# A change to a kernel

A Trainium2 kernel in raw Bass. Each change is traced through the code before it is run; then its result is given, and at the end why.

## The inputs

From the reference program:

~~~python
kernel_name = 'mk_flamingo_gated_d4_seqx_r8_32d3bf'
~~~

The reference program's inputs, by name, type and shape:

~~~text
x: float32 [8, 128, 512]
ctx_4096: float32 [8, 128, 512]
mask_BxSxS2_bk0: bool [8, 128, 128]
mask_1x1xSxS2_ff0: float32 [1, 1, 128, 128]
g_xattn: float32 [4]
g_ffn: float32 [4]
L0_xattn_Wq: float32 [512, 512]
L0_xattn_Wk: float32 [512, 128]
L0_xattn_Wv: float32 [512, 128]
L0_xattn_Wo: float32 [512, 512]
L0_ffn_A: float32 [8, 16, 512]
L0_ffn_B: float32 [8, 512, 16]
L0_ffn_Wr: float32 [8, 512]
L0_ffn_br: float32 [8]
L1_xattn_position_bias: float32 [32, 128, 128]
L1_xattn_ln_weight: float32 [512]
L1_xattn_w_q: float32 [4096, 512]
L1_xattn_w_k: float32 [4096, 512]
L1_xattn_w_v: float32 [4096, 512]
L1_xattn_w_out: float32 [512, 4096]
L1_ffn_W_base: float32 [512, 512]
L1_ffn_gate_W: float32 [8, 512]
L1_ffn_A: float32 [8, 8, 512]
L1_ffn_B: float32 [8, 512, 8]
L2_xattn_q_proj_w: float32 [4096, 512]
L2_xattn_k_proj_w: float32 [1024, 512]
L2_xattn_v_proj_w: float32 [1024, 512]
L2_xattn_o_proj_w: float32 [512, 4096]
L2_xattn_q_norm_w: float32 [128]
L2_xattn_k_norm_w: float32 [128]
L2_ffn_gate_w: float32 [1376, 512]
L2_ffn_up_w: float32 [1376, 512]
L2_ffn_down_w: float32 [512, 1376]
L2_ffn_gate_a: float32 [16, 512]
L2_ffn_gate_b: float32 [1376, 16]
L2_ffn_up_a: float32 [16, 512]
L2_ffn_up_b: float32 [1376, 16]
L2_ffn_down_a: float32 [16, 1376]
L2_ffn_down_b: float32 [512, 16]
L3_xattn_Wq: float32 [512, 4096]
L3_xattn_Wk: float32 [512, 512]
L3_xattn_Wv: float32 [512, 512]
L3_xattn_Wo: float32 [4096, 512]
L3_ffn_qweight: int32 [512, 384]
L3_ffn_weight_scale: float32 [512, 1]
L3_ffn_weight_zero_point: float32 [512, 1]
L3_ffn_bias: float32 [512]
~~~

## The kernel

This version passes the check below. Parts that the changes do not touch are left out, as marked.

~~~python
from contextlib import ExitStack
import numpy as np
import concourse.bass as bass
from concourse import mybir
F32 = mybir.dt.float32
F32R = mybir.dt.float32r
I32 = mybir.dt.int32
U8 = mybir.dt.uint8
U32 = mybir.dt.uint32
ALU = mybir.AluOpType
ACT = mybir.ActivationFunctionType
AX_X = mybir.AxisListType.X
P = 128
B = 8
D = 512
KT = D // P
# ... lines 17 to 25 left out
class Attention:
    def __init__(self, name, heads, units, period):
# ... lines 28 to 59 left out
        self.chunk = {c: n for n, c in enumerate(self.order)}
    def count_piece(self, what):
        kind, h, part = what
# ... lines 63 to 67 left out
        if kind in ("q", "k") and part == 1:
            self.order.append((kind, h))
        if kind == "v" and part == B - 1:
            self.order += [("v", h, kt) for kt in range(KT)]
    def prologue(self):
        both, tiles = range(2), range(B)
        norm = [("ln", 0, b) for b in tiles]
        q = [("q", 0, t) for t in both]
        if self.name == "L0":
            self.first = [("v0", 0, t) for t in both] + [("k", 0, t) for t in both] + norm[:5]
            self.first += [q[0]] + norm[5:] + [q[1]]
        if self.name == "L1":
            v = [("v", 0, b) for b in tiles]
            self.first = [("k", 0, t) for t in both] + v[:6] + [norm[0], v[6]] + norm[1:5]
# ... lines 82 to 87 left out
        if self.name == "L3":
            self.first = [("Vc", 0, b) for b in tiles]
            kc = [("Kc", g, t) for g in range(4) for t in both]
            self.first += kc[:3] + [w for b in range(5) for w in (norm[b], kc[3 + b])] + norm[5:]
            self.first += [("Kx", g, t) for g in range(4) for t in both]
# ... lines 93 to 95 left out
        for what in self.first:
            kind, h, part = what
# ... lines 98 to 100 left out
            if kind == "v0" and part == 1:
                self.order.append(("v0", 0))
            if kind in ("K", "V", "Vc") and part == B - 1:
                self.order += [(kind, h, kt) for kt in range(KT)]
            if kind == "Kx" and part == 1:
                self.order.append(("K", h))
            if kind == "Vx" and part == B - 1:
# ... lines 108 to 121 left out
    def pieces(self, i):
        return [(kind, i // self.U + 1, half) for kind, half, kt, n in self.parts(i) if kt + n == KT]
# ... lines 124 to 194 left out
CHUNK_AT = {c: n for n, c in enumerate(STREAM)}
STREAM_LEN = -(-len(STREAM) // RING) * RING
def build(nc, x_in, ctx_t, mask, mask_add, gates, stream, lora_bias, position_bias, ln_weight,
          qk_norm, qweight, q_scale, q_zero, q_bias, out):
    ctx = ExitStack()
    with ctx:
# ... lines 201 to 220 left out
        w_hi = sb("w_hi", [P, RING, D], F32R)
# ... lines 222 to 290 left out
        with ExitStack() as st:
            M2 = {
                "low": sb("low", [P, TOK], F32R, st),
                "sg": sb("sg", [P, 2, HALF], F32, st), "hid": sb("hid", [P, 2, HALF], F32, st),
# ... lines 295 to 299 left out
        J = [bank("proj0"), bank("proj1")]
        S = [bank("score0"), bank("score1")]
# ... lines 302 to 305 left out
        KEY_BANKS = [S[1], J[1], J[0], S[0]]
        def piece_bank(layer, what):
            no = layer.piece[what]
            return KEY_BANKS[no % 4][:, :] if what[0] == "K" else J[no % 2][:, :]
        raw_in = [sem(f"raw_in{k}") for k in range(RAW)]
        w_hi_done = sem("w_hi_done")
# ... lines 312 to 328 left out
        common = "scores turned values proj outp j_out exp pT a_hi top inv probs a_lo x_acc"
# ... lines 330 to 335 left out
        FS = [
            sems("_F0", "proj low l_turned probs s_exp sx s_turned hm h_hi h_lo outp x_acc tiny"),
            sems("_F1", "proj low l_turned probs s_exp sx s_turned hm h_hi h_lo outp x_acc tiny"),
            sems("_F2", "proj low_hi low_lo silu hid h_hi h_lo dl dl_hi dl_lo outp x_acc"),
# ... lines 340 to 345 left out
        RSQRT = 11
# ... lines 347 to 356 left out
        def tokens(b):
            return slice(b * P, (b + 1) * P)
        def half(t):
            return slice(t * HALF, (t + 1) * HALF)
# ... lines 361 to 377 left out
        def _(pool):
# ... lines 379 to 405 left out
            def block_keys(u):
# ... lines 407 to 411 left out
                pool.tensor_tensor(
                    A0["kz"][:, u % 2, :].rearrange("p (e t) -> p e t", e=4),
                    A0["kT"][:, r % 2, tokens(b)].unsqueeze(1).to_broadcast([P, 4, P]),
# ... lines 415 to 435 left out
        def _(pe):
            owed = [0]
            def mm(out_, l, r, start, stop):
                m = pe.matmul(out_, l, r, start=start, stop=stop, skip_group_check=True)
                return m
            def told(m):
                if owed[0]:
                    m.then_inc(w_free, 1)
                    owed[0] -= 1
                return m
            def mm3(out_, l, r, start, stop, last=False):
                for n, (a, b) in enumerate(((1, 0), (0, 1), (0, 0))):
                    m = mm(out_, l[a], r[b], start and n == 0, stop and n == 2)
                    if not (last and n == 2):
                        told(m)
                return m
            def ring(c, cols=slice(0, D)):
                s = c % RING
                return w_hi[:, s, cols], w_lo[:, s, cols]
            def acts(which, kt, cols):
                hi, lo = (xt_hi, xt_lo) if which == "x" else (ct_hi, ct_lo)
                return hi[:, kt, cols], lo[:, kt, cols]
            def by_feature(dst, c, which, t, kts=range(KT), last=False):
                for kt in kts:
                    m = mm3(dst, ring(c, tokens(kt)), acts(which, kt, half(t)),
                            kt == 0, kt == KT - 1, last and kt == kts[-1])
                return m
            def by_token(dst, cs, which, b, last=False):
                for kt in range(KT):
                    m = mm3(dst, acts(which, kt, tokens(b)), ring(cs[kt]),
                            kt == 0, kt == KT - 1, last and kt == KT - 1)
                return m
            def norm_tile(n, b):
# ... lines 469 to 472 left out
                for kt in range(KT):
                    m = pe.transpose(TV[b % 2][:, tokens(kt)], probs[:, b % 2, tokens(kt)], ident[:, :])
# ... lines 475 to 478 left out
            def early(n, no):
                L, s = ATT[n], AS[n]
                kind, h, part = what = L.first[no]
# ... lines 482 to 487 left out
                dst = piece_bank(L, what)
                if kind == "k":
                    pe.wait_ge(w_done, chunk_no(L, (kind, h)) + 1)
                    m = by_feature(dst, chunk_no(L, (kind, h)), "c", part, last=True)
                    owed[0] += part
                else:
                    cs = [chunk_no(L, (kind, h, kt)) for kt in range(KT)]
                    pe.wait_ge(w_done, cs[-1] + 1)
                    m = by_token(dst, cs, "c", part, last=True)
                    if part == B - 1:
                        owed[0] += KT
                m.then_inc(s["proj"], 1)
            def attention(n):
# ... lines 501 to 522 left out
                def dst(what):
                    return piece_bank(L, what)
                def first_piece(what):
                    kind, h, part = what
                    bank_free(lambda i: what, 0, None)
                    which = "x" if kind in ("q", "Kx", "Vx") else "c"
                    if which == "x":
                        wait_norm(2 * n, part + 1 if kind == "Vx" else (part + 1) * (B // 2))
                    if kind in ("K", "V", "v", "Vx"):
                        c = chunks(lambda i: (kind[0], h), 0, None)
                        by_token(dst(what), c, which, part, last=True).then_inc(s["proj"], 1)
                        if part == B - 1:
                            owed[0] += KT
                    else:
                        c = chunk(lambda i: ((kind if kind == "v0" else kind[0]), h), 0, None)
                        if kind == "v0" and part == 0:
                            for kt in range(KT):
                                pe.wait_ge(ctx_hi_done, kt + 1)
                                pe.wait_ge(ctx_done, kt + 1)
                                m = by_feature(dst(what), c, which, part, [kt], last=kt == KT - 1)
                        else:
                            m = by_feature(dst(what), c, which, part, last=True)
                        m.then_inc(s["proj"], 1)
                        if part == 1 and kind != "Kc":
                            owed[0] += 1
                def q_squares(what_f, k, it):
                    pe.wait_ge(s["sq"], at(L, lambda i: L.rstd[what_f(i)], k, it))
                    bank_ = J[(L.piece[what_f(k)] + 1) % 2][:, :]
                    for j in range(4):
                        m = mm(bank_[:, 2 * j:2 * j + 2], buf["sq"][:, tokens(j)], ones[:, :], True, True)
                    m.then_inc(s["qss"], 1)
                def turn_keys(what):
# ... lines 555 to 559 left out
                    for j in range(4):
                        m = pe.transpose(TV[b % 2][:, tokens(j)], probs[:, b % 2, tokens(j)], ident[:, :])
                    m.then_inc(s["k_turned"], 1)
                for what in L.first[L.early:]:
# ... lines 564 to 570 left out
                    if what[0] == "w":
# ... lines 572 to 575 left out
                        for nt in range(KT):
                            m = pe.transpose(S[kt % 2][:, tokens(nt)], M3["wn"][:, nt, tokens(kt)], ident[:, :])
# ... lines 578 to 584 left out
                    if what == ("v0", 0, 1):
                        pe.wait_ge(s["j_out"], 2)
                        for b in range(B):
                            m = pe.transpose(TV[b // 4][:, tokens(b % 4)], buf["vT"][:, tokens(b)], ident[:, :])
                        m.then_inc(s["vt"], 1)
                def scores(k, it):
# ... lines 591 to 598 left out
                    bank_ = S[k % 2]
                    qT = buf["qT"][:, h % 2, :]
                    if n == 0:
                        pe.wait_ge(s["kz"], k + 1)
                        b = L.batches(k)[0]
                        mm(bank_[:, :], qT[:, tokens(b)], buf["kz"][:, k % 2, :], True, True)\
                            .then_inc(s["scores"], 1)
                        return
                    for j, b in enumerate(L.batches(k)):
                        if n == 1:
                            keys = buf["kT"][:, h % 2, tokens(b)]
                        elif n == 2:
                            kv = at(L, lambda i: i // L.U // 4, k, it)
                            keys = buf["kT"][:, kv, tokens(b)] if it is None else \
                                buf["kT"][:, bass.ds(kv, 1), tokens(b)].rearrange("p a k -> p (a k)")
# ... lines 614 to 618 left out
                        m = mm(bank_[:, j * w:(j + 1) * w], qT[:, tokens(b)], keys, True, True)
                        if b != L.batches(k)[-1]:
                            told(m)
                    m.then_inc(s["scores"], 1)
                def turn(k, it):
# ... lines 624 to 626 left out
                    for j in range(4):
                        m = pe.transpose(T[:, tokens(j)], probs[:, k % 2, tokens(j)], ident[:, :])
                        if j < 3:
                            told(m)
                    m.then_inc(s["turned"], 1)
                def values(k, it):
                    pe.wait_ge(s["pT"], at(L, lambda i: i + 1, k, it))
                    if n == 0:
# ... lines 635 to 639 left out
                        for e in range(4):
                            lo = 112 - 16 * (4 * hf + e)
                            m = mm(V[:, tokens(pair % 2)], buf["vz"][:, k % 2, lo:lo + P],
                                   buf["pT"][:, k % 2, tokens(e)], hf == 0 and e == 0, hf == 1 and e == 3)
                            if e < 3:
                                told(m)
# ... lines 646 to 657 left out
                    for j, b in enumerate(L.batches(k)):
                        for kt in range(L.key_tiles):
                            if n == 1:
                                v = buf["v"][:, b, tokens(h % 4)]
# ... lines 662 to 665 left out
                            m = mm(V[:, tokens(j)], v, buf["pT"][:, 0, tokens(j * L.key_tiles + kt)],
                                   kt == 0, kt == L.key_tiles - 1)
                            if not (b == L.batches(k)[-1] and kt == L.key_tiles - 1):
                                told(m)
                    m.then_inc(s["values"], 1)
                def output(k, it, tiles=range(B)):
# ... lines 672 to 675 left out
                    for j, b in enumerate(L.batches(k)):
# ... lines 677 to 681 left out
                        a = buf["a_hi"][:, tokens(j)], buf["a_lo"][:, tokens(j)]
                        mm3(O[no % 2][:, :], a, ring(c), True, True, last=True).then_inc(s["outp"], 1)
                    if k % L.U == L.U - 1 and len(L.batches(k)) - 1 in tiles:
                        owed[0] += 1
                def step(k, it):
# ... lines 687 to 692 left out
                    for no, (kind, hf, kt, kts) in enumerate(L.parts(k)):
# ... lines 694 to 698 left out
                        done = kt + kts == KT
# ... lines 700 to 702 left out
                        m = by_feature(dst(what), c, "x" if kind == "q" else "c", hf,
                                       range(kt, kt + kts), last=done)
                        if done:
                            m.then_inc(s["proj"], 1)
                            if hf == 1:
                                owed[0] += 1
# ... lines 709 to 719 left out
                    for j, what in enumerate(L.value_pieces(k)):
# ... lines 721 to 724 left out
                        by_token(dst(what), c, "c", what[2], last=True).then_inc(s["proj"], 1)
                        if what[2] == B - 1:
                            owed[0] += KT
# ... lines 728 to 735 left out
            def mixture(n):
                s, buf, norm = FS[n], MIX[n], 2 * n + 1
                def piece(no, what, t):
# ... lines 739 to 742 left out
                    by_feature((S + J)[no][:, :], c, "x", t, last=True).then_inc(s["proj"], 1)
                    owed[0] += t
                def turn_weights():
                    pe.wait_ge(s["sx"], 1)
                    for t in range(2):
                        for j in range(4):
                            m = pe.transpose(TV[t][:, tokens(j)], buf["sx"][:, 4 * t + j, :], ident[:, :])
                            if j < 3:
                                told(m)
                        m.then_inc(s["s_turned"], 1)
                for kind, i in NORM_ORDER[n]:
                    if kind == "early":
                        early(n + 1, i)
                    elif kind == "ln":
                        norm_tile(norm, i)
                    else:
                        piece(i, kind, i)
                pe.wait_ge(s["low"], 2)
                for b in range(B):
                    m = pe.transpose(T[:, 8 * b:8 * b + 8], buf["lowT" if n else "lgT"][LOGITS[n], tokens(b)],
                                     ident[LOGITS[n], LOGITS[n]])
                m.then_inc(s["l_turned"], 1)
                if n == 0:
                    for t in range(2):
                        piece(2 + t, "A", t)
                outs = 0
                if n == 1:
                    cs = [f_chunk(1, ("W", kt)) for kt in range(KT)]
                    for b in range(B):
                        if b == DENSE_AHEAD:
                            turn_weights()
                        if b >= 2:
                            pe.wait_ge(s["x_acc"], b - 1)
                        by_token(O[b % 2][:, :], cs, "x", b, last=True).then_inc(s["outp"], 1)
                    owed[0] += KT
                    outs = B
                else:
                    turn_weights()
                c = f_chunk(n, ("B",))
                for b in range(B):
                    pe.wait_ge(s["h_hi"], b // 4 + 1)
                    pe.wait_ge(s["h_lo"], b // 4 + 1)
                    if outs + b >= 2:
                        pe.wait_ge(s["x_acc"], outs + b - 1)
                    h = buf["h_hi"][:, tokens(b)], buf["h_lo"][:, tokens(b)]
                    mm3(O[b % 2][:, :], h, ring(c), True, True, last=True).then_inc(s["outp"], 1)
                owed[0] += 1
            def swiglu():
                s, norm = FS[2], 5
                for kind, i in NORM_ORDER[2]:
                    if kind == "early":
                        early(3, i)
                    elif kind == "ln":
                        norm_tile(norm, i)
                    else:
                        c = f_chunk(2, ("A",))
                        wait_norm(norm, (i + 1) * (B // 2))
                        by_feature(S[i][:, :], c, "x", i, last=True).then_inc(s["proj"], 1)
                        owed[0] += i
                pe.wait_ge(AS[3]["j_out"], ATT[3].early)
                def stacked(dst, weights, low, weights_stand, start, stop):
                    for no, w in enumerate(weights):
                        l, r = (w, low) if weights_stand else (low, w)
                        m = mm(dst, l, r, start and no == 0, stop and no == 1)
# ... lines 807 to 826 stand in the diff
                        pe.wait_ge(s["h_hi"], 2 * j + t + 1)
                        pe.wait_ge(s["h_lo"], 2 * j + t + 1)
                        h = M2["h_hi"][:, j % 2, half(t)], M2["h_lo"][:, j % 2, half(t)]
                        m = mm3(TV[t][:, :], ring(lora, tokens(2)), h, j == 0, last, last)
                        if last:
                            m.then_inc(s["dl"], 1)
                        owed[0] += t
                def down(j, tiles):
                    d = f_chunk(2, ("d", j))
                    for b in tiles:
                        no = j * B + b + 1
                        if no > 2:
                            pe.wait_ge(s["x_acc"], no - 2)
                        h = M2["h_hi"][:, j % 2, tokens(b)], M2["h_lo"][:, j % 2, tokens(b)]
                        mm3(O[b % 2][:, :], h, ring(d), True, True, last=True).then_inc(s["outp"], 1)
# ... lines 842 to 853 stand in the diff
                for b in range(B):
                    pe.wait_ge(s["dl_lo"], b // 4 + 1)
                    pe.wait_ge(s["x_acc"], HIDDEN_TILES * B + b - 1)
                    stacked(O[b % 2][:, :], ring(c), M2["dl"][:, tokens(b)], False, True, True)\
                        .then_inc(s["outp"], 1)
                owed[0] += 1
            def quantised():
                s, norm = FS[3], 7
                for i in range(B + 2):
                    if i < B:
                        norm_tile(norm, i)
                    b = i - 2
                    if b < 0:
                        continue
                    wait_norm(norm, b + 1)
                    if b >= 2:
                        pe.wait_ge(s["x_acc"], b - 1)
                    for kt in range(KT):
                        m = mm3(O[b % 2][:, :], acts("x", kt, tokens(b)),
                                (M3["wT_hi"][:, kt, :], M3["wT_lo"][:, kt, :]),
                                kt == 0, kt == KT - 1, kt == KT - 1)
                    m.then_inc(s["outp"], 1)
            attention(0)
            mixture(0)
            attention(1)
            mixture(1)
            attention(2)
            swiglu()
            attention(3)
            quantised()
        @block.scalar
        def _(act):
            def copy(dst, src, scale=None):
                if scale is None:
                    return act.activation(dst, src, ACT.Copy)
                return act.activation(dst, src, ACT.Copy, scale=scale)
            def norm_hi(n, b):
                act.wait_ge(ln_turned, B * n + b + 1)
                copy(xt_hi[:, :, tokens(b)], TV[b % 2][:, :].rearrange("p (k t) -> p k t", k=KT))\
                    .then_inc(ln_hi, 1)
            def early_out(n, no):
                if no == 2:
                    early_out(n, 0)
                    early_out(n, 1)
                L, s, buf = ATT[n], AS[n], BUF[n]
                kind, h, part = what = L.first[no]
                act.wait_ge(s["proj"], no + 1)
                if kind == "k":
                    dst = buf["kT"][:, 0, half(part)]
                elif kind == "Vc":
                    dst = buf["v"][:, 0, part, :]
                else:
                    dst = buf["v"][:, part, 0:D]
                copy(dst, piece_bank(L, what)).then_inc(s["j_out"], 1)
            def attention(n):
                L, s, buf = ATT[n], AS[n], BUF[n]
                phase_start(act, 2 * n)
                if n == 1:
                    act.dma_start(buf["m8"][:, :, :], mask).then_inc(phase_in["L1"], 16)
# ... lines 913 to 924 left out
                def leave_bank(what_f, k, it):
                    what = what_f(k)
                    kind, h, part = what
                    src = piece_bank(L, what)
                    by_tile = src.rearrange("p (b t) -> p b t", b=4)
                    act.wait_ge(s["proj"], at(L, lambda i: L.piece[what_f(i)], k, it))
# ... lines 931 to 936 left out
                    if kind == "q":
                        dst, scale = buf["qT"][:, h % 2, half(part)], q_scale_
                    elif kind == "k":
                        dst = buf["kT"][:, h % 2, half(part)]
                    elif kind == "v0":
                        dst = buf["vT"][:, half(part)]
                    elif kind == "v":
                        dst = buf["v"][:, part, :]
                    elif kind == "V":
                        dst = buf["v"][:, part, h * D:(h + 1) * D]
                    elif kind in ("Kc", "Kx"):
                        o = 0 if kind == "Kc" else P
                        dst, src = buf["kT"][:, h, 4 * part:4 * part + 4, o:o + P], by_tile
                    else:
                        dst = buf["v"][:, 0 if kind == "Vc" else 1, part, :]
                    copy(dst, src, scale).then_inc(s["j_out"], 1)
                def keys_out(what):
# ... lines 954 to 956 left out
                    act.activation(buf["kT"][:, 4 * g:4 * g + 4, tokens(b)],
                                   TV[b % 2][:, :].rearrange("p (h t) -> p h t", h=4),
                                   ACT.Copy, scale=buf["qk_w"][:, 0:1]).then_inc(s["k_out"], 1)
                for what in L.first[L.early:]:
# ... lines 961 to 963 left out
                    if what[0] == "w":
                        kt = what[2]
                        act.wait_ge(FS[3]["w_turned"], kt + 1)
                        copy(M3["wT_hi"][:, kt, :], S[kt % 2][:, :]).then_inc(FS[3]["wT_hi"], 1)
# ... lines 968 to 987 left out
                def step(k, it):
                    if n:
                        turned_out(k, it)
                    if k < L.NU:
# ... lines 992 to 996 left out
                        src = S[k % 2] if n in (0, 3) else probs[:, k % 2, :]
# ... lines 998 to 1004 left out
                        turned_out(k, it)
                    per = {2: 4 * L.U, 3: 8 * L.U}.get(n, 0)
                    if per and k % per == 1 and k < L.NU:
                        if k > 1:
                            act.wait_ge(s["values"], at(L, lambda i: i - 1, k, it))
                        kv = at(L, lambda i: i // per, k, it)
                        cols = bass.ds(kv * P, P)
                        if n == 2:
                            copy(buf["vc"][:, :, :], buf["v"][:, :, cols]).then_inc(s["vc"], 1)
                        else:
                            copy(buf["vc"][:, :, :, :].rearrange("p a b d -> p (a b) d"),
                                 buf["v"][:, :, :, :].rearrange("p a b d -> p (a b) d")[:, :, cols])\
                                .then_inc(s["vc"], 1)
                    for j in range(len(L.pieces(k))):
                        leave_bank(lambda i, j=j: L.pieces(i)[j], k, it)
                    u = k - L.lag_v
                    if L.has_V(k) and not (n == 0 and u % 2 == 0):
                        act.wait_ge(s["values"], at(L, lambda i: i - L.lag_v + 1, k, it))
                        w = L.nb * P
                        o = u // 2 % 2 * P if n == 0 else 0
                        copy(buf["a_hi"][:, 0:w], V[:, o:o + w]).then_inc(s["a_hi"], 1)
                    for j in range(len(L.value_pieces(k))):
                        leave_bank(lambda i, j=j: L.value_pieces(i)[j], k, it)
                run_steps(act, L, step)
            def mixture(n):
                s, buf, norm = FS[n], MIX[n], 2 * n + 1
                phase_start(act, norm)
                if n == 0:
                    act.dma_start(buf["ex"][:, :], lora_bias).then_inc(phase_in["F0"], 16)
                def low_out(no):
                    act.wait_ge(s["proj"], no + 1)
                    copy(buf["lgT" if n == 0 and no < 2 else "lowT"][:, half(no % 2)], (S + J)[no][:, :]).then_inc(s["low"], 1)
                for kind, i in NORM_ORDER[n]:
                    if kind == "early":
                        early_out(n + 1, i)
                    elif kind == "ln":
                        norm_hi(norm, i)
                    else:
                        low_out(i)
                act.wait_ge(s["probs"], 1)
                act.activation(buf["pr"][:, :, :], buf["pr"][:, :, :], ACT.Exp).then_inc(s["s_exp"], 1)
                if n == 0:
                    low_out(2)
                    low_out(3)
                for t in range(2):
                    act.wait_ge(s["hm"], t + 1)
                    copy(buf["h_hi"][:, half(t)], buf["hm"][:, half(t)]).then_inc(s["h_hi"], 1)
            def swiglu():
                s, norm = FS[2], 5
                phase_start(act, norm)
                for kind, i in NORM_ORDER[2]:
                    if kind == "early":
                        early_out(3, i)
                    elif kind == "ln":
                        norm_hi(norm, i)
                    else:
                        act.wait_ge(s["proj"], i + 1)
                        copy(M2["low"][:, half(i)], S[i][:, :]).then_inc(s["low_hi"], 1)
# ... lines 1063 to 1074 stand in the diff
                for t in range(2):
                    act.wait_ge(s["dl"], t + 1)
                    copy(M2["dl"][:, half(t)], TV[t][:, :]).then_inc(s["dl_hi"], 1)
            def quantised():
                s, norm = FS[3], 7
                for b in range(B):
                    norm_hi(norm, b)
            for kt in range(KT):
                act.dma_start(A0["ctx_raw"][:, kt, :], ctx_t[kt]).then_inc(ctx_in[kt], 16)
            act.dma_start(gate[:, :], gates).then_inc(gate_in, 16)
            for t in range(2):
                tiles = slice(4 * t, 4 * t + 4)
                act.dma_start(x[:, tiles, :], x_in[tiles].rearrange("b p d -> p b d")).then_inc(x_in_s[t], 16)
            for kt in range(KT):
                act.wait_ge(ctx_in[kt], 16)
                copy(ct_hi[:, kt, :], A0["ctx_raw"][:, kt, :]).then_inc(ctx_hi_done, 1)
            act.wait_ge(gate_in, 16)
            act.activation(gate[:, :], gate[:, :], ACT.Tanh).then_inc(gate_done, 1)
            act.wait_ge(ctx_done, KT)
            act.dma_start(A1["pb"][:, :, :], position_bias).then_inc(pb_in, 16)
            attention(0)
            mixture(0)
            attention(1)
            mixture(1)
            attention(2)
            swiglu()
            attention(3)
            quantised()
        @block.vector
        def _(dve):
            def rsqrt_step(j, v, y, t):
                if j == 0:
                    return dve.tensor_scalar(t.bitcast(I32), v.bitcast(I32), 1, None, ALU.logical_shift_right)
                if j == 1:
                    return dve.tensor_scalar(y.bitcast(I32), t.bitcast(I32), -1.0, float(0x5F3759DF),
                                             ALU.mult, ALU.add)
                if j % 3 == 2:
                    return dve.tensor_tensor(t, y, y, ALU.mult)
                if j % 3 == 0:
                    return dve.scalar_tensor_tensor(out=t, in0=t, scalar=-0.5, in1=v, op0=ALU.mult, op1=ALU.mult)
                return dve.scalar_tensor_tensor(out=y, in0=t, scalar=1.5, in1=y, op0=ALU.add, op1=ALU.mult)
            def rsqrt(v, y, t, sem_, base, final):
                for j in range(RSQRT):
                    if j:
                        dve.wait_ge(sem_, base + j)
                    last = final is not None and j == RSQRT - 1
                    rsqrt_step(j, v, y, t).then_inc(final if last else sem_, 1)
                if final is None:
                    dve.wait_ge(sem_, base + RSQRT)
            LN_STEPS = 2 * B + 1 + RSQRT
            def tile_stats(n, b):
                if n == 0:
                    dve.wait_ge(x_in_s[b // 4], 16)
                elif n % 2:
                    L = ATT[n // 2]
                    dve.wait_ge(AS[n // 2]["x_acc"], max(t for (u, tb), t in L.tile.items() if tb == b))
                else:
                    dve.wait_ge(*ADDS[n - 1])
                dve.bn_stats(stats[:, b, :], x[:, b, :]).then_inc(ln_tiny, 1)
# ... lines 1134 to 1137 left out
            def norm_scale(tiles, done):
                dve.wait_ge(ln_tiny, done)
                for b in tiles:
                    dve.bn_aggr(mv[:, b, :], stats[:, b, :]).then_inc(ln_tiny, 1)
                done = done + len(tiles)
                some = slice(tiles[0], tiles[-1] + 1)
                dve.wait_ge(ln_tiny, done)
                dve.tensor_scalar(nt[:, 0, some], mv[:, some, 1], EPS, None, ALU.add).then_inc(ln_tiny, 1)
                dve.wait_ge(ln_tiny, done + 1)
                rsqrt(nt[:, 0, some], rstd[:, some], nt[:, 1, some], ln_tiny, done + 1, None)
# ... lines 1148 to 1152 left out
            def norm_lo(n, b):
                dve.wait_ge(ln_hi, B * n + b + 1)
                dve.tensor_tensor(xt_lo[:, :, tokens(b)], TV[b % 2][:, :].rearrange("p (k t) -> p k t", k=KT),
                                  f32(xt_hi[:, :, tokens(b)]), ALU.subtract).then_inc(ln_lo, 1)
            def attention(n):
# ... lines 1158 to 1171 left out
                def key_rows(what):
# ... lines 1173 to 1186 left out
                    for j, no in enumerate((m - 1, m)):
# ... lines 1188 to 1193 left out
                def query_rstd(what_f, k, it, steps=(0, RSQRT + 1)):
                    _, h, part = what_f(k)
                    src = J[(L.piece[what_f(k)] + 1) % 2][:, 0:8].rearrange("p (j a) -> p j a", a=2)[:, :, 0]
                    base = at(L, lambda i: newton_base(L, what_f(i)), k, it)
                    for j in range(*steps):
# ... lines 1199 to 1201 left out
                        else:
                            dve.wait_ge(s["newton"], base + j)
                            o = rsqrt_step(j - 1, nt[:, 0, 0:4], buf["rq"][:, 2 * (h % 2) + part, :],
# ... lines 1205 to 1214 left out
                def rows(b):
# ... lines 1216 to 1219 left out
                for what in L.first:
# ... lines 1221 to 1228 left out
                    elif what[0] == "ln":
                        b = what[2]
                        if not normed:
# ... lines 1232 to 1236 left out
                            rows(0)
                            normed = True
                        if b + 1 < B:
                            rows(b + 1)
# ... lines 1241 to 1247 left out
                def add_tiles(k, it, tiles=range(B), after=lambda j: None):
                    for j, b in enumerate(L.batches(k - L.lag_o)):
                        if j not in tiles:
                            continue
                        no_f = (lambda i, j=j: L.tile[(i - L.lag_o, L.batches(i - L.lag_o)[j])])
                        dve.wait_ge(s["outp"], at(L, no_f, k, it))
                        if no_f(k) > B:
                            dve.wait_ge(s["x_acc"], at(L, lambda i: no_f(i) - B, k, it))
                        dve.scalar_tensor_tensor(out=x[:, b, :], in0=O[no_f(k) % 2][:, :], scalar=g,
                                                 in1=x[:, b, :], op0=ALU.mult, op1=ALU.add)\
                            .then_inc(s["x_acc"], 1)
                        after(j)
# ... lines 1260 to 1267 left out
                def step(k, it):
# ... lines 1269 to 1271 left out
                    if k < L.NU:
                        h = k // L.U
                        width = L.key_tiles * P
                        rows = D // width
                        bank_ = S[k % 2][:, :].rearrange("p (j t) -> p j t", j=rows)
                        pr = probs[:, k % 2, :].rearrange("p (j t) -> p j t", j=rows)
# ... lines 1278 to 1304 left out
                        else:
                            dve.tensor_reduce(top[:, k % 2, 0:rows], bank_, AX_X, ALU.max, negate=True)\
# ... lines 1307 to 1310 left out
                        if n == 2 and L.has_O(k):
                            add_tiles(k, it, range(2), lambda j: small(5 + j))
# ... lines 1313 to 1319 left out
                        dve.reciprocal(inv[:, k % 2, 0:rows], sums[:, k % 2, 0:rows]).then_inc(s["inv"], 1)
                        small(7)
                        dve.wait_ge(s["inv"], at(L, lambda i: i + 1, k, it))
                        dve.tensor_tensor(pr, pr, inv[:, k % 2, 0:rows].unsqueeze(2).to_broadcast([P, rows, width]),
# ... lines 1324 to 1334 left out
                def through(k, it, small=lambda a, b=None: None):
                    if L.has_O(k):
                        if n == 2 and k < L.NU:
                            add_tiles(k, it, range(2, B), lambda j: small(7 + j))
                        else:
                            add_tiles(k, it)
# ... lines 1341 to 1379 left out
            def dequantise():
# ... lines 1381 to 1384 left out
                for c, (w, shift) in enumerate(((0, 0), (0, 6), (1, 0), (2, 0))):
# ... lines 1386 to 1392 left out
            def weight_lo(kt):
                s = FS[3]
                dve.wait_ge(s["wT_hi"], kt + 1)
                dve.tensor_tensor(M3["wT_lo"][:, kt, :], S[kt % 2][:, :], f32(M3["wT_hi"][:, kt, :]),
# ... lines 1397 to 1408 left out
            def mixture(n):
# ... lines 1410 to 1442 left out
                dve.wait_ge(s["s_exp"], 1)
                then(dve.tensor_reduce(red, pr, AX_X, ALU.add))
                then(dve.reciprocal(red2, red))
                then(dve.tensor_tensor(pr, pr, over_experts(red2), ALU.mult))
                if n == 0:
                    then(dve.tensor_scalar(pw, pr, 8.0 * 2.0, None, ALU.mult))
                    rank = 16
                else:
                    order = buf["ex"][:, :].unsqueeze(1).to_broadcast([P, B, 8])
                    def pick(sel, tmp):
                        then(dve.tensor_reduce(red, pw, AX_X, ALU.max))
                        then(dve.tensor_tensor(tmp, pw, over_experts(red), ALU.is_equal))
                        then(dve.tensor_tensor(tmp, tmp, order, ALU.mult))
                        then(dve.tensor_reduce(red2, tmp, AX_X, ALU.max))
                        then(dve.tensor_tensor(sel, tmp, over_experts(red2), ALU.is_equal))
                    then(dve.tensor_copy(pw, pr))
                    pick(s1, s2)
                    add_out(1, 0)
                    then(dve.scalar_tensor_tensor(out=pw, in0=s1, scalar=-4.0, in1=pr, op0=ALU.mult, op1=ALU.add))
                    pick(s2, s2)
                    then(dve.tensor_tensor(s1, s1, s2, ALU.add))
                    then(dve.tensor_tensor(pw, pr, s1, ALU.mult))
                    then(dve.tensor_reduce(red, pw, AX_X, ALU.add))
                    then(dve.reciprocal(red2, red))
                    then(dve.tensor_tensor(pw, pw, over_experts(red2), ALU.mult))
                    then(dve.tensor_scalar(pw, pw, 2.0, None, ALU.mult))
                    rank = 8
                for b in range(B):
                    o = dve.tensor_copy(buf["sx"][:, b, 0:8 * rank].rearrange("p (e r) -> p e r", e=8),
                                        pw[:, b, :].unsqueeze(2).to_broadcast([P, 8, rank]))
                o.then_inc(s["sx"], 1)
                outs = 0
                if n == 1:
                    for b in range(1, DENSE_AHEAD):
                        add_out(b + 1, b)
                    outs = B
                dve.wait_ge(s["low"], 2 if n else 4)
                for t in range(2):
                    dve.wait_ge(s["s_turned"], t + 1)
                    dve.tensor_tensor(buf["hm"][:, half(t)], TV[t][:, :], buf["lowT"][:, half(t)], ALU.mult)\
                        .then_inc(s["hm"], 1)
                for t in range(2):
                    dve.wait_ge(s["h_hi"], t + 1)
                    dve.tensor_tensor(buf["h_lo"][:, half(t)], buf["hm"][:, half(t)],
                                      f32(buf["h_hi"][:, half(t)]), ALU.subtract).then_inc(s["h_lo"], 1)
                for b in range(DENSE_AHEAD if n else B, B):
                    add_out(b + 1, b)
                for b in range(B):
                    add_out(outs + b + 1, b, b + 1 if outs else None)
            def swiglu():
                s, norm = FS[2], 5
                g = gate[:, 6:7]
                norm_all(norm)
                def low_parts(what, banks, hi_done, lo_done):
                    for t in range(2):
                        dve.wait_ge(s[hi_done], t + 1)
                        rows = M2[what][32:64, half(t)]
                        dve.tensor_tensor(rows, banks[t][32:64, :], f32(rows), ALU.subtract)\
                            .then_inc(s[lo_done], 1)
# ... lines 1502 to 1508 stand in the diff
                                      M2["sg"][:, t, :], ALU.mult).then_inc(s["hid"], 1)
                    dve.wait_ge(s["h_hi"], no + 1)
                    dve.tensor_tensor(M2["h_lo"][:, j % 2, half(t)], M2["hid"][:, t, :],
                                      f32(M2["h_hi"][:, j % 2, half(t)]), ALU.subtract)\
                        .then_inc(s["h_lo"], 1)
                def add_tiles(j, tiles):
                    for b in tiles:
                        add_tile(s, g, j * B + b + 1, b)
# ... lines 1517 to 1526 stand in the diff
                low_parts("dl", TV, "dl_hi", "dl_lo")
                add_tiles(HIDDEN_TILES - 1, range(B))
                add_tiles(HIDDEN_TILES, range(B))
            def add_tile(s, g, no, b):
                dve.wait_ge(s["outp"], no)
                if no > B:
                    dve.wait_ge(s["x_acc"], no - B)
                dve.scalar_tensor_tensor(out=x[:, b, :], in0=O[b % 2][:, :], scalar=g, in1=x[:, b, :],
                                         op0=ALU.mult, op1=ALU.add).then_inc(s["x_acc"], 1)
            def quantised():
                s, norm = FS[3], 7
                g = gate[:, 7:8]
                dve.wait_ge(phase_in["F3"], 64)
                def add(b):
                    dve.wait_ge(s["outp"], b + 1)
                    dve.wait_ge(s["biased"], b + 1)
                    dve.scalar_tensor_tensor(out=x[:, b, :], in0=O[b % 2][:, :], scalar=g, in1=x[:, b, :],
                                             op0=ALU.mult, op1=ALU.add).then_inc(s["x_acc"], 1)
                def after(b):
                    dve.scalar_tensor_tensor(out=x[:, b, :], in0=M3["bias"][:, :], scalar=g, in1=x[:, b, :],
                                             op0=ALU.mult, op1=ALU.add).then_inc(s["biased"], 1)
                    if b >= 2:
                        add(b - 2)
                norm_all(norm, after)
                for b in range(B - 2, B):
                    add(b)
            attention(0)
            mixture(0)
            attention(1)
            mixture(1)
            attention(2)
            swiglu()
            attention(3)
            quantised()
def by_feature_chunk(w_t, m, width=P):
    out = np.zeros((P, KT, P), w_t.dtype)
    out[:, :, :width] = w_t[:, m * width:(m + 1) * width].reshape(KT, P, width).transpose(1, 0, 2)
    return out.reshape(P, D)
def by_token_chunk(w_t, g, kt):
    return w_t[kt * P:(kt + 1) * P, g * D:(g + 1) * D]
def rows_chunk(w, r):
    out = np.zeros((P, D), w.dtype)
    part = w[r * P:(r + 1) * P]
    out[:len(part)] = part
    return out
def lay_out_stream(a):
    t = {k: np.ascontiguousarray(v.T) for k, v in a.items() if k in (
        "L1_xattn_w_q", "L1_xattn_w_k", "L1_xattn_w_v", "L1_xattn_w_out", "L2_xattn_q_proj_w",
        "L2_xattn_k_proj_w", "L2_xattn_v_proj_w", "L2_xattn_o_proj_w", "L1_ffn_W_base", "L0_ffn_Wr",
        "L1_ffn_gate_W", "L2_ffn_gate_w", "L2_ffn_up_w", "L2_ffn_down_w", "L2_ffn_gate_a",
        "L2_ffn_up_a", "L2_ffn_down_a", "L2_ffn_gate_b", "L2_ffn_up_b", "L2_ffn_down_b")}
    wk_rep = np.repeat(a["L0_xattn_Wk"].reshape(D, 8, 1, 16), 4, axis=2).reshape(D, D)
    low_a = [a[f"L{n}_ffn_A"].reshape(-1, D).T for n in range(2)]
    low_b = [a[f"L{n}_ffn_B"].transpose(0, 2, 1).reshape(-1, D) for n in range(2)]
    def chunk(phase, c):
        kind, i = c[0], c[1:]
        if phase == "L0":
            w = {"q": a["L0_xattn_Wq"], "k": wk_rep, "v0": a["L0_xattn_Wv"]}
# ... lines 1585 to 1635 left out
    for no, (phase, c) in enumerate(STREAM):
        stream[no] = chunk(phase, c)
    return stream
def kernel(**inputs):
# ... lines 1640 to 1642 left out
    def rows(v):
        return np.ascontiguousarray(np.broadcast_to(v.reshape(1, -1), (P, v.size)))
    arrays = {
# ... lines 1646 to 1649 left out
        "gates": rows(np.concatenate([a["g_xattn"], a["g_ffn"]])),
        "stream": lay_out_stream(a),
        "lora_bias": rows(a["L0_ffn_br"]),
        "position_bias": np.ascontiguousarray(a["L1_xattn_position_bias"].transpose(1, 0, 2)),
        "ln_weight": rows(a["L1_xattn_ln_weight"]),
# ... lines 1655 to 1658 left out
        "q_bias": rows(a["L3_ffn_bias"]),
# ... lines 1660 to 1668 left out
~~~

## The check

Each version is built for the chip and then run in the instruction-level simulator with its race detector on. The run must end, and the outputs must be finite and agree with the reference within bounds. A version can fail by a data race, a semaphore race, a deadlock, NaN or inf, wrong values, a read of memory that it has not written, or a refusal by the build. The simulator fills memory that was never written with NaN and refuses most reads of bytes that still belong to an earlier tile.

## Change 1, to the kernel above

~~~diff
--- before.py
+++ after.py
@@ -807,20 +807,29 @@
                         if not (stop and no == 1):
                             told(m)
                     return m
-                def gate_or_up(j, t, w):
-                    no = 2 * j + t
+                def gate_or_up(j, w, part):
                     lora, c = f_chunk(2, ("l", j)), f_chunk(2, ("gu"[w], j))
-                    if w == 0 and no >= 2:
-                        pe.wait_ge(s["hid"], no - 1)
-                    if j == 0:
-                        pe.wait_ge(s["low_lo"], t + 1)
-                    dst = (J if t == 0 else S)[w][:, :]
-                    stacked(dst, ring(lora, tokens(w)), M2["low"][:, half(t)], True, True, False)
-                    for kt in range(KT):
-                        last = kt == KT - 1
-                        m = mm3(dst, ring(c, tokens(kt)), acts("x", kt, half(t)), False, last, last)
-                    m.then_inc(s["proj"], 1)
-                    owed[0] += t
+                    dst = J[w][:, :], S[w][:, :]
+                    if part == 0:
+                        if j:
+                            pe.wait_ge(s["hid" if w else "silu"], 2 * j)
+                        else:
+                            pe.wait_ge(s["low_lo"], 2)
+                        for no, rows in enumerate(ring(lora, tokens(w))):
+                            for t in range(2):
+                                told(mm(dst[t], rows, M2["low"][:, half(t)], no == 0, False))
+                    for kt in (0, 1) if part == 0 else (2, 3):
+                        both = ring(c, tokens(kt))
+                        for no, (a, b) in enumerate(((1, 0), (0, 1), (0, 0))):
+                            done = kt == KT - 1 and no == 2
+                            for t in range(2):
+                                m = mm(dst[t], both[a], acts("x", kt, half(t))[b], False, done)
+                                if done:
+                                    m.then_inc(s["proj"], 1)
+                                else:
+                                    told(m)
+                    if w or not j:
+                        owed[0] += part
                 def down_low(j):
                     lora, last = f_chunk(2, ("l", j)), j == HIDDEN_TILES - 1
                     for t in range(2):
@@ -842,12 +851,13 @@
                     if B - 1 in tiles:
                         owed[0] += 1
                 for j in range(HIDDEN_TILES):
-                    for no, (t, w) in enumerate(((0, 0), (0, 1), (1, 0), (1, 1))):
-                        gate_or_up(j, t, w)
-                        if j and no == 0:
+                    for no in range(4):
+                        gate_or_up(j, no // 2, no % 2)
+                        if j and no == 1:
                             down_low(j - 1)
-                        if j:
-                            down(j - 1, range(2 * no, 2 * no + 2))
+                            owed[0] += 1
+                        if j and no:
+                            down(j - 1, range(3 * no - 3, min(3 * no, B)))
                 down_low(HIDDEN_TILES - 1)
                 down(HIDDEN_TILES - 1, range(B))
                 c = f_chunk(2, ("b",))
@@ -1063,12 +1073,13 @@
                 for j in range(HIDDEN_TILES):
                     for t in range(2):
                         no = 2 * j + t
-                        act.wait_ge(s["proj"], 2 + 2 * no + 1)
+                        act.wait_ge(s["proj"], 2 + 4 * j + t + 1)
                         if no >= 2:
                             act.wait_ge(s["hid"], no - 1)
                         act.activation(M2["sg"][:, t, :], (J if t == 0 else S)[0][:, :], ACT.Silu)\
                             .then_inc(s["silu"], 1)
-                        act.wait_ge(s["hid"], no + 1)
+                    for t in range(2):
+                        act.wait_ge(s["hid"], 2 * j + t + 1)
                         if j >= 2:
                             act.wait_ge(s["outp"], (j - 1) * B)
                         copy(M2["h_hi"][:, j % 2, half(t)], M2["hid"][:, t, :]).then_inc(s["h_hi"], 1)
@@ -1502,7 +1513,7 @@
                 def hidden(j, t):
                     no = 2 * j + t
                     dve.wait_ge(s["silu"], no + 1)
-                    dve.wait_ge(s["proj"], 2 + 2 * no + 2)
+                    dve.wait_ge(s["proj"], 2 + 4 * j + t + 3)
                     if no >= 2:
                         dve.wait_ge(s["h_hi"], no - 1)
                     dve.tensor_tensor(M2["hid"][:, t, :], (J if t == 0 else S)[1][:, :],
@@ -1517,10 +1528,8 @@
                 low_parts("low", S, "low_hi", "low_lo")
                 for j in range(HIDDEN_TILES):
                     if j:
-                        add_tiles(j - 1, range(0, 2))
+                        add_tiles(j - 1, range(0, 6))
                     hidden(j, 0)
-                    if j:
-                        add_tiles(j - 1, range(2, 6))
                     hidden(j, 1)
                     if j:
                         add_tiles(j - 1, range(6, B))
~~~

### Trace

1. Hunks in order.
   - PE `gate_or_up(j, w, part)`: one weight and both token halves, banks `J[w]` and `S[w]`, in two calls. It touches waits on `silu`, `hid` and `low_lo`, two `proj` increments per weight, and the `owed` count.
   - PE loop: four calls per `j`. `down_low(j - 1)` moves to no=1 with `owed[0] += 1` after it, and `down` gets tiles 0-2, 3-5, 6-7.
   - ACT: `proj` thresholds `2 + 4 * j + t + 1`. Both Silu come first, then both `h_hi` copies.
   - DVE `hidden`: threshold `2 + 4 * j + t + 3`.
   - DVE loop: tiles 0-5 are added before both `hidden` calls, 6-7 after.

2. Banks and arithmetic. The old `dst` was `(J if t == 0 else S)[w]`. The new `dst = J[w][:, :], S[w][:, :]` indexed by `t` is the same bank: gate t0 J[0], gate t1 S[0], up t0 J[1], up t1 S[1].
   Per bank the order is lora hi (start True), lora lo, then kt 0..3, each with (1,0), (0,1), (0,0). `both[a]` stands and `acts(...)[b]` moves, as `mm3` did with `l[a], r[b]`. Part 0 covers kt 0, 1 and part 1 covers 2, 3, so each kt occurs once.
   Does alternating two open groups damage the bits? The Trainium skill's PSUM page says that a first-flag matmul clears one bank over the quadrants it writes, and a second open group is harmful only in the same bank and quadrant. J[w] and S[w] are separate bank tiles. Only the first lora matmul of each starts. Sums are unchanged.

3. `proj` numbering. The two A pieces give 2. Calls for j run (w0,p0), (w0,p1), (w1,p0), (w1,p1), and only kt=3, no=2 increments, t0 then t1. So j=0: gate t0 3, gate t1 4, up t0 5, up t1 6. ACT waits 3 and 4; DVE waits 5 and 6. For j=1 the counts are 7, 8, 9, 10, with ACT at 7, 8 and DVE at 9, 10. All increments come from PE, whose matmuls complete in program order by the TensorE page. The total of 2 + 4·HIDDEN_TILES is unchanged. The `done` matmul is not also passed to `told`, so it gets only `proj`.

4. First overwrite of the banks, j=0. S[0] and S[1] held the low-rank outputs. DVE `low_parts("low", S, "low_hi", "low_lo")` reads them after ACT's copy, and it also finishes rows 32:64 of `M2["low"]`. The new wait is `pe.wait_ge(s["low_lo"], 2)` for both weights, so both halves of `low` and both S banks are settled before part 0. J banks of the early pieces are covered by `pe.wait_ge(AS[3]["j_out"], ATT[3].early)`. The x operand was covered by `wait_norm(norm, (i + 1) * (B // 2))` with i=1, all eight tiles.

5. Later overwrites, j≥1. Does gate(j) overwrite J[0] or S[0] while read? Their only reader in the loop is ACT's Silu of (j-1, 0) and (j-1, 1), counts 2j-1 and 2j; the wait is `s["silu"] >= 2 * j`. Does up(j) overwrite J[1] or S[1]? The reader is the DVE product in `hidden`, counts to 2j; the wait is `s["hid"] >= 2 * j`. The reads by product and Silu during the other weight's writes hit other banks, so no collision follows. Part 1 has no wait, but it continues banks already owned by part 0.

6. ACT reorder and SBUF buffers. `sg[:, t]` for no is written after `hid >= no - 1`, so the product no-2 has read it. For j=1, t=1: no=3, hid ≥ 2, already reached in j=0. DVE writes `hid[:, t]` after `h_hi >= no - 1`, so ACT's copy of no-2 is done. Its own earlier read for `h_lo` needs a look: that read must be over before the overwrite, and the printed lines have the same DVE instruction order and the same waits around it. For t=0 of j, the previous `h_lo` of that slot is two products back, and PE's `down_low(j-1)` waited on `h_lo >= 2j`, followed by `outp` which DVE waits on in `add_tiles(j - 1, ...)` before `hidden(j, 0)`. That chain orders it.
   `h_hi[:, j % 2]`: ACT waits `outp >= (j - 1) * B`, the whole of down(j-2), and its `down_low` was issued earlier on PE. `h_lo` follows `h_hi >= no + 1`, so it inherits this.

7. Cycle check, j=0. PE issues all of gate and up without a later wait that is not already met. ACT does Silu 0 and 1; DVE does `hidden(0,0)`, which waits `h_hi >= 1`; ACT supplies it after `hid >= 1`. Then t=1 the same way. Closed.
   j=1: PE gate waits silu ≥ 2, then `down_low(0)` waits `h_hi`, `h_lo` up to 2: available. `down(0, 0..2)`: no=3 waits x_acc 1, given by DVE `add_tiles(0, range(0, 6))`. no=2: up part 0 waits hid ≥ 2, already met, then down tiles 3-5. DVE finishes six adds. no=3: up part 1 raises `proj` to 9 and 10, then down tiles 6, 7 wait x_acc 5 and 6, which are among the six adds. DVE `hidden(1,0)` waits silu 3, proj 9, h_hi 1; ACT's Silu needs gate only. Then `hidden(1,1)`, then adds 6, 7.
   j=2: down(1, 0) has no=9 and waits x_acc 7, given by add (0,6) after `hidden(1,1)`. ACT's `h_hi` waits outp ≥ 8: down(0) ended in j=1. Middle and last trips repeat this. After the loop, `down(last, range(B))` meets DVE's adds 0..7 in order. No cycle.

8. Ring accounting. `w_free` is a bare count, so releases must follow stream order. Old middle order: l(j-1) in `down_low`, g(j) after gate t1, u(j), d(j-1). The new gate(j) finishes before `down_low(j-1)` reads l(j-1). Is g(j) released ahead of l(j-1)? `if w or not j` suppresses it for w=0, j≥1; `down_low` adds one for l(j-1), then `owed[0] += 1` adds g(j). Next, w=1 part 1 adds u(j), and tile 7 adds d(j-1). The sequence is l, g, u, d as before; j=0 gives g0, u0. Both counts are added after the last read of those chunks.
   The two owed are told by the first `mm3` of `down`, whose n=0 and n=1 matmuls are not last. Totals per j are equal.

9. Could the later release of l(j-1) starve the ring? The layout of `STREAM`, `RING` and the body of `f_chunk` are left out. At the first call of each j, both versions ask for l(j) and g(j) with the same counts released: at j=1 g0 told and u0 owed; at j=2 up to u1 told and d0 owed. Between that call and `down_low`, the new code asks for only l(j) and g(j) again, already resident. u(j) and d(j-1) are asked for after l(j-1) and g(j) are owed; down(0..2) follows `down_low`, as before, with one more owed, and its first matmul comes after the d wait. At that point u(j-1) and d(j-2) were already told by the gate's matmuls, as in the old order. The old loop waited for d(j-1) with only l(j-1) owed, so demand is no tighter. u(j) is awaited after those are told.

10. Leaving the phase. `down_low(last)` waits for the last `h_hi` and `h_lo`, which follow the last Silu and product, so attention(3) finds J and S free. `stacked` stays defined for the tail call. `low_parts("dl", ...)` and the final adds are untouched.

11. Weighing. No fault was found. The riskiest new access is gate(j) writing S[0] while only `silu` is awaited; it is closed by `pe.wait_ge(s["hid" if w else "silu"], 2 * j)`, since Silu alone reads those banks. The next risk, chunk release order, is closed by the deferred `owed[0] += 1`. The unseen ring lines leave a small residue. The forecast is a pass.

Verdict before the run: it passes the check (chance of passing: 92 in 100).

### Result

The version passed the check. It also gave the right result on a Trainium2 chip.

## Why change 1 passed

A near version failed with a data race:

~~~text
RaceCondition: Single-core race (core 0)
WRITE(w_hi) without proper synchronization with prior op READ(w_hi) which is PE instruction #8394, but this WRITE is only synchronized with PE instructions through #8389.
Prior Instruction I-6896 :  PE Matmult out=[dt.float32@value_set:[[512, 128], [1, 512]]] in=[dt.float32r@hid_hi_set+512:[[2048, 128], [1, 512]], dt.float32r@w_hi_set+2816:[[4096, 128], [1, 128]]] start_tensor_calc=False stop_tensor_calc=False tile_size=(128, 128) tile_position=(0, 0) 
[cut]
~~~

From that version to this one:

~~~diff
--- before.py
+++ after.py
@@ -829,5 +829,6 @@
                                 else:
                                     told(m)
-                    owed[0] += part
+                    if w or not j:
+                        owed[0] += part
                 def down_low(j):
                     lora, last = f_chunk(2, ("l", j)), j == HIDDEN_TILES - 1
@@ -855,4 +856,5 @@
                         if j and no == 1:
                             down_low(j - 1)
+                            owed[0] += 1
                         if j and no:
                             down(j - 1, range(3 * no - 3, min(3 * no, B)))
~~~

The easiest thing to break was the release of weight slots. In the code `told` adds one to `w_free` and names no chunk, so releases must come in the order in which the chunks are to be replaced.

Gate(j) now finishes before `down_low(j - 1)` reads `ring(lora, tokens(2))`. The near version's bare `owed[0] += part` therefore owed a release after the gate, and `down_low` spent it on its first `told` matmul, where the next release due was that of the older lora chunk, still being read.

The message fits. `w_hi_set+2816` is slot 5, column 256, the start of `tokens(2)`; `hid_hi_set+512` is `half(1)` with `j % 2` equal to 0. The read is thus the last product of `down_low` for t=1, #8394, while the WRITE was ordered only through #8389. Likely #8389 is that call's first matmul, being five earlier in a call of six; the message does not say so. The writer's wait is left out.

Now `if w or not j` withholds the gate's release for j≥1, `down_low` adds the lora's by `owed[0] += t`, and the new `owed[0] += 1` adds the gate's after it. The order is l, g, u, d again, as the replaced loop had it.

Bank reuse holds through `pe.wait_ge(s["hid" if w else "silu"], 2 * j)`.

The trace in hindsight. The forecast was right. Step 8 decided it: it asked whether g(j) is released ahead of l(j-1), and closed that with the two lines by which the near version differs.

Step 9 has a false clause: "u(j-1) and d(j-2) were already told by the gate's matmuls". At j=2, u(1) was told earlier, by the `mm3` of `down(0, range(6, 8))`, as the same step's "up to u1 told" implies; only d(0) is told by the gate. At j=1 the gate tells u(0). The conclusion is unaffected.

Step 6's "the same DVE instruction order" holds only inside `hidden`: the loop's order changed, as step 1 lists, since tiles 2 to 5 are now added before `hidden(j, 0)` and not between the two calls. The chain through `h_lo`, `outp` and `add_tiles` that step 6 then gives does order the access.

Step 9 also rested on the left-out `f_chunk` and stream layout; the run settles that doubt, as it ended without a deadlock.

To carry over. When a reordering moves reads of ring chunks and slots are freed by a bare count, list the releases in the new issue order and check that each chunk's last read precedes every release that the writer can take for it.
